# A change to a kernel

A Trainium2 kernel in raw Bass. Each change is traced through the code before it is run; then its result is given, and at the end why.

## The inputs

From the reference program:

~~~python
kernel_name = 'mk_lm_tower_d1_tok_ids256_r4_009238'
~~~

The reference program's inputs, by name, type and shape:

~~~text
x: int32 [8, 512]
L0_tok_base_embeddings: float32 [8000, 64]
L0_tok_rule_transform: float32 [100, 64, 64]
L0_tok_token_rules: int32 [8000]
L0_attn_Q: float32 [8, 32, 64]
L0_attn_K: float32 [8, 32, 64]
L0_attn_VO: float32 [8, 64, 64]
L0_ffn_Wg: float32 [64, 8]
L0_ffn_bg: float32 [8]
L0_ffn_bias: float32 [8]
L0_ffn_W1: float32 [8, 64, 128]
L0_ffn_b1: float32 [8, 128]
L0_ffn_W2: float32 [8, 128, 64]
L0_ffn_b2: float32 [8, 64]
~~~

## The kernel

This version passes the check below. Parts that the changes do not touch are left out, as marked.

~~~python
from contextlib import ExitStack
from itertools import chain
import numpy as np
import concourse.bass as bass
from concourse import mybir
COPIES = 8
def shape_constants():
    p = np.arange(128)
    eye = np.eye(128)
    before = (p[:, None] < p[None, :]).astype(np.float64)
    ramp = np.broadcast_to(p[None, :], (128, 128))
    cols = np.stack([p, p + 128], axis=1)
    c = np.arange(8)
    earlier = np.broadcast_to((c[None, :] < c[:, None]).reshape(1, 64), (128, 64))
    copy = (p % COPIES)[:, None]
    return np.concatenate([eye, before, ramp, cols, earlier, copy], axis=1).astype(np.float32)
def packed_weights(Q, K, VO, Wg, bg, gbias, W1, b1, W2, b2):
    H, R, D = Q.shape
    NE, _, HID = W1.shape
# ... lines 20 to 23 left out
    vo = np.zeros((2, D, H // 2, 2, D), np.float32)
    row0 = np.zeros((2, D, H // 2, D), np.float32)
    for hh in range(2):
# ... lines 27 to 33 left out
def lm_tower_kernel(nc, ids_in, table, rules, weights, consts, out, dims):
    F32, F32R, BF16, I32 = mybir.dt.float32, mybir.dt.float32r, mybir.dt.bfloat16, mybir.dt.int32
    ALU, ACT, AX = mybir.AluOpType, mybir.ActivationFunctionType, mybir.AxisListType
    B, T, VOCAB, D, NR, H, R, NE, HID = dims
    ROW = table.shape[1]
    J = T // 128
    NC = B * J
    QC = 8
    NQ = NC // QC
    TS = 64
# ... lines 44 to 46 left out
    SPAN = ((0, FIRST), (FIRST, NC))
    NG = [-(-(NR + ((hi - lo) * 128 - 1) // TS) // GT) for lo, hi in SPAN]
    BASE = (0, NG[0])
    TOTAL = NG[0] + NG[1]
# ... lines 51 to 53 left out
    XNR, XAR = 2, 3
    NE_IN = 8
    AHEAD = 3
    WARM = 10
    NPAIR = H // 2
# ... lines 59 to 64 left out
    with ctx:
        def sb(name, shape, dt=F32):
            return ctx.enter_context(nc.sbuf_tensor(name, shape, dt))
        def sem(name):
            return ctx.enter_context(nc.semaphore(name))
        bank = [ctx.enter_context(nc.psum_tensor(f"bank{i}", [128, 512], F32)) for i in range(8)]
        emb_sorted = [nc.dram_tensor(f"emb_sorted{i}", (NG[i] * 512, D), F32, kind="Internal").ap() for i in range(2)]
        y_sorted = [nc.dram_tensor(f"y_sorted{i}", (NG[i] * 512, D), F32, kind="Internal").ap() for i in range(2)]
        NPROB = 4
        cst = sb("cst", [128, 387 + QC * QC])
        ident, before_f, ramp_f, part_f = cst[:, 0:128], cst[:, 128:256], cst[:, 256:384], cst[:, 384:386]
        copy_f = cst[:, 386 + QC * QC:387 + QC * QC]
        earlier = cst[:, 386:386 + QC * QC].rearrange("p (c k) -> p c k", k=QC)
        before = sb("before", [128, 128], BF16)
# ... lines 79 to 87 left out
        w2_f = parts[2].rearrange("p (e d) -> p e d", e=NE)
        b1_f, b2_f, wg_f = parts[3], parts[4], parts[5]
# ... lines 90 to 92 left out
        w1_h = sb("w1_h", [128, NE * HID], F32R)
        w1_l = sb("w1_l", [128, NE * HID], F32R)
        wg_h = sb("wg_h", [128, NE], F32R)
        wg_l = sb("wg_l", [128, NE], F32R)
        ones_r = sb("ones_r", [32, 128], F32R)
        ones_f = sb("ones_f", [128, 128])
        hbuf = sb("hbuf", [128, NC, D])
        xn = sb("xn", [128, XNR, J, 2, D])
        xn2 = sb("xn2", [128, J, 2, D])
        xa = sb("xa", [128, XAR, J, D])
        pos = sb("pos", [128, NC], I32)
        mark = sb("mark", [1, 1])
        xs = sb("xs", [128, 2, 512], F32R)
# ... lines 106 to 109 left out
        ctxT = sb("ctxT", [128, 2, NPAIR, 512])
        srow = sb("srow", [8, 512])
        rsum = sb("rsum", [128, J, 2, NPAIR])
        ln_c = sb("ln_c", [128, J, D])
        ln_q = sb("ln_q", [128, J, D])
        ln_s = sb("ln_s", [128, 8, J])
        gt = sb("gt", [128, 8, J, NE])
        gs = sb("gs", [128, 8, J])
        gi = sb("gi", [128, NE])
        comb = sb("comb", [128, J, NE])
        r_sb = sb("r_sb", [128, NR * D])
        hid = r_sb[:, 0:NE * 512].rearrange("p (e n) -> p e n", n=512)
        vtmp = r_sb[:, NE * 512:NE * 512 + 16 * D].rearrange("p (i n) -> p i n", i=2)
# ... lines 123 to 126 left out
        e_in = sb("e_in", [128, NE_IN, 4 * D])
        y_out = sb("y_out", [TS, 4, GT * D])
        eT = sb("eT", [128, 2, 512])
        with ExitStack() as part:
# ... lines 131 to 134 left out
            def tb(name, shape, dt=F32):
                return part.enter_context(nc.sbuf_tensor(name, shape, dt))
# ... lines 137 to 149 left out
        with ExitStack() as part:
            qs = part.enter_context(nc.sbuf_tensor("qs", [97, 2, H, 512], F32R))
            ks = part.enter_context(nc.sbuf_tensor("ks", [97, 2, H, 512], F32R))
            prob = part.enter_context(nc.sbuf_tensor("prob", [128, NPROB, 2, 512], F32))
        names = """scatters_issued xa_set xn2_ready stack_0 stack_1 stack_2 stack_3 cst_in ids_in
            rules_in w_in zero_set zeroed_0 zeroed_1 ids_ok oh_ok cons_ok rz_ok ranked pos_ok trule_ok trowed trow_ok
            scattered_0 scattered_1 eT_ps eT_ok y_ps y_ok xn_ready xa_ready w_h ones_ok w_ok xT_ps x_hi xs_ready
# ... lines 157 to 193 stand in the diff
        def proj_at(nb):
            return {1: ((0, 2), (0, 2), (0, 3), (0, 3)), 2: ((0, 14), (0, 14), (0, 15), (0, 15))}.get(
# ... lines 196 to 203 stand in the diff
                todo.append(("mt", b, 1))
            if k in BACK and 0 <= b - 3 < B:
                todo.append(("back", b - 3, BACK.index(k)))
            todo += [("xT", nb, 0) for nb in range(B) if x_at(nb) == (b, k)]
            todo += [("proj", nb, i) for nb in range(B) for i in range(4) if proj_at(nb)[i] == (b, k)]
            if k == XT2 and 0 <= b - 2 < B:
                todo.append(("xT2", b - 2, 0))
            if k == RT and 0 <= b - 1 < B:
                todo.append(("rt", b - 1, 0))
            if k == GATE and 0 <= b - 2 < B:
                todo.append(("gate", b - 2, 0))
            if k == MT[0] and 0 <= b + 1 < B:
                todo.append(("mt", b + 1, 0))
            if k in VO_STEPS and 0 <= b - 1 < B:
                todo.append(("vo", b - 1, VO_STEPS.index(k)))
            if 0 <= b - 2 < B:
                todo += [("up", b - 2, e) for e in range(NE) if UP[e] == k]
                todo += [("down", b - 2, p) for p in range(3) if DOWN[p] == k]
            for g in range(TOTAL - BASE[1] + 1):
                if R_AT[g] == (b, k):
# ... lines 224 to 237 stand in the diff
            if kind == "rule":
                eng.wait_ge(S["y_ok"], b + 1)
            if kind == "mt":
                eng.wait_ge(S["negm_ready"], 2 * b + i + 1)
# ... lines 242 to 251 left out
            if kind == "gate":
                eng.wait_ge(S["gate_used"], b + 1)
            if kind == "up":
                eng.wait_ge(S["relu_done"], NE * b + i + 1)
            if kind == "down":
# ... lines 257 to 272 stand in the diff
        def load_pair(eng, n):
            i = n >= NP0
            g, at_ = PAIRS[n][0] - BASE[i], 2 * n % NE_IN
            w = len(PAIRS[n])
            eng.dma_start(e_in[:, at_:at_ + w, :], es[i][:, g:g + w, :]).then_inc(e_in_sem[i][n % (NE_IN // 2)], 16)
# ... lines 278 to 289 left out
        def _(sp):
# ... lines 291 to 310 left out
            def stack(b, g):
# ... lines 312 to 318 left out
                for s, src in enumerate((qk_h, qk_h, qk_l) if b else ()):
                    sp.dma_start(ks[32 * s:32 * s + 32, b % 2, 2 * g:2 * g + 2, :].bitcast(F32),
                                 src[32 * g:32 * g + 32, 2:4, :].bitcast(F32)).then_inc(S[f"stack_{g}"], 16)
            def max_row(b, half):
                sp.wait_ge(S["negm_ready"], 2 * b + half + 1)
# ... lines 324 to 331 stand in the diff
                    for hh in range(2):
                        sp.dma_start(srow[4 * hh:4 * hh + 4, :], ctxT[64 * hh:64 * hh + 1, (b - 1) % 2, :, :]).then_inc(S["srow_in"], 16)
                    sp.wait_ge(S["srow_in"], 32 * b)
                if 0 <= b + 1 < B:
# ... lines 336 to 340 left out
                if 0 <= b + 2 < B:
                    stack(b + 2, 0)
                    stack(b + 2, 1)
                if 1 <= b and b + 1 < B:
# ... lines 345 to 355 stand in the diff
            def fetch(chunks):
                for c in chunks:
                    nc.gpsimd.indirect_dma_start(etok[:, c, :], None, table,
# ... lines 359 to 407 left out
            def fold(a_, done, ready):
                nonlocal n
                _, b, i = a_
# ... lines 411 to 413 left out
                src = v
                width = 4 * D
                at = 0
                while width >= D:
                    nc.gpsimd.tensor_tensor(a[:, at:at + width], src[:, 0:width], src[:, width:2 * width], ALU.add).then_inc(S["pool_chain"], 1)
                    n += 1
                    pool.wait_ge(S["pool_chain"], n)
                    src = a[:, at:at + width]
                    at += width
                    width //= 2
                nc.gpsimd.tensor_tensor(hbuf[:, c, :], hbuf[:, c, :], src, ALU.add).then_inc(S[ready], 1)
            for b in range(-2, B + 1):
                if 2 <= b + 2 < B:
# ... lines 427 to 435 stand in the diff
            act.wait_ge(S["zero_set"], 1)
            for i, parts in enumerate((3, 4)):
                if i:
# ... lines 439 to 455 left out
            for b in range(-2, B + 1):
                for k in range(16):
# ... lines 458 to 463 left out
                    step = 16 * b + k + 1
                    for u in (2 * step, 2 * step + 1):
                        if 0 <= u < 32 * B:
                            act.wait_ge(S["st_ps"], u + 1)
                            if step >= NPROB:
# ... lines 469 to 475 stand in the diff
                            act.wait_ge(S["vo_ps"], J * (b - 1))
                            act.wait_ge(S["srow_in"], 32 * (b - 1))
                        nc.scalar.copy(ctxT[:, b % 2, pair, :], bank[5][:]).then_inc(S["ctx_copied"], 1)
                    for a in aux_at(b, k):
                        kind, ab, i = a
# ... lines 481 to 486 left out
                        if kind == "rule":
                            act.wait_ge(S["y_ps"], ab + 1)
                            store_sent(act, ab - 4)
                            nc.scalar.copy(y_out[:, ab % 4, :], ring(a)[0:TS, :]).then_inc(S["y_ok"], 1)
                        if kind == "xT":
                            act.wait_ge(S["xT_ps"], ab + 1)
                            if ab >= 1:
                                act.wait_ge(S["proj_ps"], 4 * ab)
# ... lines 495 to 512 stand in the diff
                                for g in range(4):
                                    act.wait_ge(S[f"stack_{g}"], 96 * ab)
                            nc.scalar.copy(qk_h[:, i, :], ring(a)[:]).then_inc(S["qk_hi"], 1)
                        if kind == "mt":
# ... lines 517 to 524 left out
        def _(dve):
            V = nc.vector
            linked = [0]
            def link(ins):
                linked[0] += 1
                ins.then_inc(S["dve_chain"], 1)
                dve.wait_ge(S["dve_chain"], linked[0])
# ... lines 532 to 549 left out
            def look(i, q):
                c0, c1 = q * QC, (q + 1) * QC
                lo = SPAN[i][0]
                rf, rt = rule[:, 0, c0:c1], rule[:, 1, c0:c1]
# ... lines 554 to 603 left out
            def run(steps):
                for _ in steps:
                    pass
# ... lines 607 to 621 left out
            for g in range(NG[0]):
# ... lines 623 to 625 left out
                if 5 <= g < 9 or g >= 11:
                    next(later, None)
            run(later)
            starts(1)
# ... lines 630 to 650 stand in the diff
                link(V.tensor_scalar(s_[5].bitcast(I32), s_[4].bitcast(I32), -1.0, float(0x5F3759DF), ALU.mult, ALU.add))
                for i in range(3):
                    if i == 1:
                        yield
                    link(V.scalar_tensor_tensor(s_[6], s_[5], -0.5, s_[5], ALU.mult, ALU.mult))
                    link(V.tensor_tensor(s_[7], s_[6], s_[3], ALU.mult))
                    link(V.scalar_tensor_tensor(s_[5], s_[7], 1.5, s_[5], ALU.add, ALU.mult))
                yield
# ... lines 659 to 678 stand in the diff
                link(V.tensor_tensor(l, l, bg_f[:, 1, :].unsqueeze(1).to_broadcast(w3), ALU.add))
                def pick(l_, m_, i_, oh_):
                    link(V.tensor_reduce(m_, l_, AX.X, ALU.max))
                    link(V.tensor_tensor(eq, l_, over_e(m_), ALU.is_equal))
# ... lines 683 to 690 left out
                V.tensor_tensor(dd, m2, m1, ALU.subtract).then_inc(S["gd_ready"], 1)
                yield
                dve.wait_ge(S["ge_ready"], b + 1)
                link(V.tensor_scalar(w2_, ee, 1.0, None, ALU.add))
                link(V.reciprocal(w1_, w2_))
# ... lines 696 to 702 stand in the diff
            for b in range(-2, B + 1):
                if b == -2:
                    run(layernorm(0, "xn_ready"))
                for k in range(16):
# ... lines 707 to 722 stand in the diff
                        dve.wait_ge(S["s_ps"], n + 1)
                        if nb >= 1 and u % 16 == 0:
                            dve.wait_ge(S["mt_ps"], 2 * nb - 1 + u // 16)
                        V.tensor_reduce(mx[:, u // 16, u % 16:u % 16 + 1], bank[3 + n % 2][:], AX.X, ALU.max).then_inc(S["mx_done"], 1)
                    for a in aux_at(b, k):
                        kind, ab, i = a
                        if kind == "xT":
                            dve.wait_ge(S["x_hi"], ab + 1)
                            lo_rows = xs[64:128, 0, :]
# ... lines 732 to 746 stand in the diff
                            dve.wait_ge(S["qk_hi"], 4 * ab + i + 1)
                            V.tensor_tensor(qk_l[:, i, :], ring(a)[:], qk_h[:, i, :].bitcast(F32), ALU.subtract).then_inc(S["qk_lo"], 1)
# ... lines 749 to 762 stand in the diff
        @block.tensor
        def _(pe):
            M = nc.tensor.matmul
            pe.wait_ge(S["cons_ok"], 2)
            def count(i, q):
                lo, hi = SPAN[i]
# ... lines 769 to 771 left out
                for c in range(q * QC, (q + 1) * QC):
                    M(bank[4][:, 0:NR], before[:], oh[:, c - lo, :], start=c == lo, stop=c == hi - 1)
                    last = M(bank[5][:, 0:NR], ones_bf[:], oh[:, c - lo, :], start=c == lo, stop=c == hi - 1)
# ... lines 775 to 791 left out
            def turn(g, out_):
# ... lines 793 to 795 left out
                for i in range(2):
                    last = nc.tensor.transpose(out_[:, i * 128:(i + 1) * 128], e_in[:, at_, 2 * i * D:2 * (i + 1) * D], ident)
                last.then_inc(S["eT_ps"], 1)
            def apply(g, out_):
                pe.wait_ge(S["eT_ok"], g + 1)
                for s in range(GT):
                    col = s % 2 * 256 + s % 4 // 2 * 128 + s // 4 * TS
                    at_ = tile_at[g][s]
                    last = M(out_[0:TS, s * D:(s + 1) * D], eT[:, g % 2, col:col + TS],
# ... lines 805 to 828 left out
            def aux(a):
                kind, b, i = a
                out_ = ring(a)
# ... lines 832 to 836 left out
                if kind == "rT":
                    columns(b)
                    turn(b, out_)
# ... lines 840 to 848 stand in the diff
                    M(out_[:], wqk_h[:, i, :], xs[:, 0, :], start=True, stop=False)
# ... lines 850 to 883 stand in the diff
                    last.then_inc(S["vo_ps"], 1)
            for b in range(-2, B + 1):
                for k in range(16):
# ... lines 887 to 899 stand in the diff
                    def score_tile():
                        if not todo:
                            return
# ... lines 903 to 906 left out
                        if n >= 2:
                            pe.wait_ge(S["mx_done"], n - 1)
                        M(bank[3 + n % 2][:], qs[0:96, nb % 2, h, tt * 128:(tt + 1) * 128], ks[0:96, nb % 2, h, :],
# ... lines 910 to 928 stand in the diff
def kernel(**inputs):
    import concourse.bacc as bacc
    from concourse.bass_utils import run_bass_kernel_spmd
# ... lines 932 to 948 left out
    experts, _, hidden = weights[5 + 1].shape
    lm_tower_kernel(nc, *args, out, (batch, seq, vocab, width, rules.shape[0], heads, rank, experts, hidden))
    return run_bass_kernel_spmd(nc, [arrays], core_ids=[0]).results[0]["out"]
~~~

## The check

Each version is built for the chip and then run in the instruction-level simulator with its race detector on. The run must end, and the outputs must be finite and agree with the reference within bounds. A version can fail by a data race, a semaphore race, a deadlock, NaN or inf, wrong values, a read of memory that it has not written, or a refusal by the build. The simulator fills memory that was never written with NaN and refuses most reads of bytes that still belong to an earlier tile. The race detector takes semaphore waits and drains, with what follows from them, as order. Queue order serves between TensorE's matmuls and transposes, except in the row-tile case below; on another engine it does not order a compute instruction's write after an earlier compute instruction's read, whatever the distance. It also counts as data races, when nothing orders them, two engines on one PSUM bank and 32-partition quadrant, reads included; two matmuls from different row tiles of one tiling mode into one bank and quadrant; and two Pool instructions in which different Q7 cores both read or both write the same 16 partitions, the cores being counted from each operand's start partition. A wait on an engine's compute instruction covers its earlier compute instructions. Most reads of SBUF or PSUM bytes last written under another tensor's name are refused, padding included.

## Change 1, to the kernel above

~~~diff
--- before.py
+++ after.py
@@ -157,37 +157,53 @@
             xT2_ps x2_hi xs2_ready proj_ps qk_hi qk_lo ks_one s_ps mx_done mt_ps negm_ready m_in
             st_ps exp_done pv_done ctx_copied srow_in rt_ps rsum_ready vo_ps vo_used h1_ready
             gate_ps gate_used gd_ready ge_ready up_ps relu_done dn_ps dn_ok bk_ps bk_used h2_ready
-            out_done dve_chain pool_chain""".split()
+            h1_last h2_last out_done dve_chain pool_chain""".split()
         S = {n: sem(n) for n in names}
         e_got = [sem(f"e_got{q}") for q in range(NQ)]
         e_in_sem = [[sem(f"e_in{i}_{n}") for n in range(NE_IN // 2)] for i in range(2)]
         y_loaded = [sem(f"y_loaded{b}") for b in range(B)]
         y_out_sem = [[sem(f"y_out{i}_{n}") for n in range(4)] for i in range(2)]
-        RING = 2
         XT, PROJ, MT, RT, VO_STEPS = 4, (5, 6, 7, 8), (13, 5), 6, (9, 11, 13, 14)
         XT2, GATE, UP, DOWN, BACK = 7, 8, (9, 10, 11, 12, 13, 14, 15, 15), (12, 15, 15), (1, 2, 3, 4)
-        def last_products(k):
-            def down(b):
-                return [("down", b, p) for p in range(NE // 2)]
+        LAST = B - 1
+        HALF = J // 2
+        HW = HALF * 128
+        def tiles_of(f):
+            return (0, J) if f < LAST else ((f - LAST) * HALF, (f - LAST + 1) * HALF)
+        def pass_of(b, i):
+            return b if b < LAST else LAST + i // HALF
+        def last_stage(k):
+            def up(f, experts):
+                return [("up", f, e) for e in experts]
+            def down(f, pairs=range(NE // 2)):
+                return [("down", f, p) for p in pairs]
             def back(b, tiles):
                 return [("back", b, j) for j in tiles]
-            def up(b, experts):
-                return [("up", b, e) for e in experts]
-            def vo(i):
-                return [("vo", B - 1, i)]
-            return {0: [("down", B - 3, 3), ("xT2", B - 2, 0)],
-                    1: back(B - 3, (0, 1)) + [("gate", B - 2, 0)],
-                    2: back(B - 3, (2, 3)) + [("rt", B - 1, 0)],
-                    3: up(B - 2, (0,)) + vo(0) + up(B - 2, (1,)),
-                    4: vo(1) + up(B - 2, (2, 3)),
-                    5: vo(2) + up(B - 2, (4,)),
-                    6: vo(3) + up(B - 2, (5,)),
-                    7: up(B - 2, (6, 7)),
-                    8: down(B - 2) + back(B - 2, (0, 1)),
-                    9: back(B - 2, (2, 3)),
-                    10: [("xT2", B - 1, 0), ("gate", B - 1, 0)],
-                    11: up(B - 1, (0, 1)), 12: up(B - 1, (2, 3)), 13: up(B - 1, (4, 5)), 14: up(B - 1, (6, 7)),
-                    15: down(B - 1) + back(B - 1, range(J))}[k]
+            return {0: down(LAST - 3, (3,)),
+                    1: back(LAST - 3, (0,)) + [("rt", LAST - 1, 0)],
+                    2: back(LAST - 3, (1,)) + [("vo", LAST - 1, 0)],
+                    3: back(LAST - 3, (2,)) + [("vo", LAST - 1, 1), ("xT2", LAST - 2, 0)],
+                    4: back(LAST - 3, (3,)) + [("vo", LAST - 1, 2), ("gate", LAST - 2, 0)],
+                    5: [("mt", LAST, 1)] + up(LAST - 2, (0,)) + [("vo", LAST - 1, 3)] + up(LAST - 2, (1,)) + [("pick", LAST - 2, 0)],
+                    6: up(LAST - 2, (2, 3, 4)) + [("weigh", LAST - 2, 0), ("norm", LAST - 1, 0)],
+                    7: up(LAST - 2, (5, 6, 7)) + [("pick", LAST - 2, 1)],
+                    8: down(LAST - 2, (0, 1, 2)),
+                    9: down(LAST - 2, (3,)) + [("xT2", LAST - 1, 0)] + back(LAST - 2, (0,)),
+                    10: back(LAST - 2, (1, 2, 3)) + [("gate", LAST - 1, 0)],
+                    11: up(LAST - 1, (0, 1, 2)) + [("pick", LAST - 1, 0)],
+                    12: up(LAST - 1, (3, 4, 5)) + [("weigh", LAST - 1, 0)],
+                    13: up(LAST - 1, (6, 7)) + [("vo", LAST, 0), ("rt", LAST, 0), ("vo", LAST, 1), ("pick", LAST - 1, 1)],
+                    14: down(LAST - 1),
+                    15: back(LAST - 1, (0, 1)) + [("norm", LAST, 0)]}[k]
+        def ending():
+            f = LAST
+            return ([("back", f - 1, 2), ("xT2", f, 0), ("back", f - 1, 3), ("vo", f, 2), ("vo", f, 3), ("gate", f, 0), ("rt", f + 1, 0),
+                     ("fold", f, 2), ("fold", f, 3)]
+                    + [("up", f, e) for e in range(NE)] + [("norm", f + 1, 0)] + [("down", f, p) for p in range(NE // 2)]
+                    + [("xT2", f + 1, 0), ("pick", f, 0), ("weigh", f, 0), ("pick", f, 1), ("back", f, 0), ("back", f, 1), ("gate", f + 1, 0)]
+                    + [("up", f + 1, e) for e in range(NE)] + [("pick", f + 1, 0), ("weigh", f + 1, 0), ("pick", f + 1, 1)]
+                    + [("down", f + 1, p) for p in range(NE // 2)]
+                    + [("back", f, 2), ("fold", f, 2 + J), ("back", f, 3), ("fold", f, 3 + J)])
         R_AT = [(-1, 14), (-1, 15)] + [(0, g // 3) for g in range(18)]
         def x_at(nb):
             return {1: (0, 2), 2: (0, 13)}.get(nb, (nb - 2, XT))
@@ -196,8 +212,10 @@
                 nb, [(nb - 2, k) for k in PROJ])
         def aux_at(b, k):
             todo = []
+            if b == LAST:
+                return last_stage(k)
             if b == B:
-                return last_products(k)
+                return [] if k else ending()
             if k == 0 and 0 <= b - 3 < B:
                 todo.append(("down", b - 3, 3))
             if k == MT[1] and 0 <= b < B:
@@ -224,14 +242,24 @@
                     todo += [("rT", BASE[1] + g, 0)] if g < NG[1] else []
                     todo += [("rule", BASE[1] + g - 1, 0)] if g else []
             return todo
-        order = [a for b in range(-2, B + 1) for k in range(16) for a in aux_at(b, k)]
+        order = [a for b in range(-2, B + 1) for k in range(16) for a in aux_at(b, k)
+                 if a[0] not in ("norm", "pick", "weigh", "fold")]
         slot = {a: n for n, a in enumerate(order)}
+        three, six = slot["up", LAST - 2, 2], slot["back", LAST - 1, 2]
+        place_of = [6 + n % 2 if n < three else (6, 7, 4)[n % 3] if n < six else (6, 7, 4, 0, 1, 2)[n % 6]
+                    for n in range(len(order))]
         def ring(a):
-            return bank[6 + slot[a] % RING]
+            return bank[place_of[slot[a]]]
         def drained(eng, a):
-            n = slot[a] - RING
-            if n < 0:
+            here = place_of[slot[a]]
+            users = [n for n in range(slot[a]) if place_of[n] == here]
+            if not users:
+                if here == 4:
+                    eng.wait_ge(S["mx_done"], 32 * B)
+                if here < 3:
+                    eng.wait_ge(S["exp_done"], 32 * B)
                 return
+            n = users[-1]
             kind, b, i = order[n]
             if kind == "rT":
                 eng.wait_ge(S["eT_ok"], b + 1)
@@ -257,16 +285,34 @@
                 eng.wait_ge(S["dn_ok"], NE // 2 * b + i + 1)
             if kind == "back":
                 eng.wait_ge(S["bk_used"], J * b + i + 1)
-        sums = [a for a in order if a[0] in ("vo", "back")]
+        def at_once(a):
+            return a[1] == LAST and a[2] >= HALF
+        sums = [a for a in order if a[0] in ("vo", "back") and not at_once(a)]
         term = {a: n for n, a in enumerate(sums)}
         def folded(eng, a):
-            if term[a] >= 2:
+            if not at_once(a) and term[a] >= 2:
                 kind, b, i = sums[term[a] - 2]
                 eng.wait_ge(S["h1_ready" if kind == "vo" else "h2_ready"], J * b + i + 1)
         def s_units(b, k):
             nb, kk = divmod(16 * b + k + LEAD, 16)
             return [(nb, 2 * kk), (nb, 2 * kk + 1)] if 0 <= nb < B else []
-        gate_exps = [(b + 2, 15) for b in range(B - 2)] + [(B, 5), (B, 14)]
+        gate_exps = [(b + 2, 15) for b in range(B - 3)]
+        def scored(u):
+            ub, r = divmod(u, 32)
+            k = r // 2
+            if ub < LAST:
+                return ub, r // 8, r // 2 % 4, None
+            return ub, k // 8 * 2 + k // 2 % 2, k % 2 * 2 + r % 2, k // 4 % 2
+        def summed(n):
+            return bank[5 if n < 2 else (3, 5)[n % 2]]
+        def x2_of(f):
+            return xs[:, 1, :] if f < LAST else xs[:, 0, (f - LAST) * HW:(f - LAST + 1) * HW]
+        def hid_of(f):
+            if f < LAST:
+                return hid
+            if f == LAST:
+                return e_in[:].rearrange("p g n -> p (g n)").rearrange("p (e n) -> p e n", n=HW)
+            return ctxT[:, (LAST - 1) % 2].rearrange("p q t -> p (q t)").rearrange("p (e n) -> p e n", n=HW)
         NST = 3
         es = [t.rearrange("(g p s) d -> p g (s d)", p=128, s=4) for t in emb_sorted]
         ys = [t.rearrange("(g h m s) d -> g m h (s d)", h=2, m=TS, s=4) for t in y_sorted]
@@ -324,8 +370,11 @@
                 sp.dma_start(qs[96:97, b % 2, 4 * half:4 * half + 4, :].rearrange("o h (t n) -> o (h t) n", n=128).bitcast(F32),
                              negm[:, half, :].bitcast(F32)).then_inc(S["m_in"], 16)
                 sp.wait_ge(S["m_in"], 32 * b + 16 * half + 16)
-            for b in range(-2, B + 1):
-                if 0 <= b - 1 < B:
+            def put(b, lo, hi):
+                sp.dma_start(out[b].rearrange("(p j) d -> p j d", j=J)[:, lo:hi, :],
+                             hbuf[:, b * J + lo:b * J + hi, :]).then_inc(S["out_done"], 16)
+            for b in range(-2, B):
+                if 0 <= b - 1 < LAST:
                     sp.wait_ge(S["ctx_copied"], NPAIR * b)
                     if b >= 2:
                         sp.wait_ge(S["rt_ps"], b - 1)
@@ -345,11 +394,26 @@
                     max_row(b + 1, 0)
                 if 0 <= b + 2 < B:
                     stack(b + 2, 2)
-                for done in range(B - 3, B) if b == B else range(b - 3, b - 2) if b >= 3 else ():
-                    sp.wait_ge(S["h2_ready"], J * (done + 1))
-                    sp.dma_start(out[done].rearrange("(p j) d -> p j d", j=J),
-                                 hbuf[:, done * J:(done + 1) * J, :]).then_inc(S["out_done"], 16)
-            sp.wait_ge(S["out_done"], 16 * B)
+                if 3 <= b < B:
+                    sp.wait_ge(S["h2_ready"], J * (b - 2))
+                    put(b - 3, 0, J)
+            def half_row(th):
+                sp.wait_ge(S["ctx_copied"], NPAIR * LAST + (6, 8)[th])
+                sp.wait_ge(S["rt_ps"], LAST)
+                for hh in range(2):
+                    sp.dma_start(srow[4 * hh:4 * hh + 4, th * HW:(th + 1) * HW],
+                                 ctxT[64 * hh:64 * hh + 1, LAST % 2, :, th * HW:(th + 1) * HW]).then_inc(S["srow_in"], 16)
+            half_row(0)
+            sp.wait_ge(S["h2_ready"], J * (LAST - 1))
+            put(LAST - 2, 0, J)
+            half_row(1)
+            sp.wait_ge(S["h2_ready"], J * LAST)
+            put(LAST - 1, 0, J)
+            sp.wait_ge(S["h2_ready"], J * LAST + HALF)
+            put(LAST, 0, HALF)
+            sp.wait_ge(S["h2_last"], HALF)
+            put(LAST, HALF, J)
+            sp.wait_ge(S["out_done"], 16 * (B + 1))
         @block.gpsimd
         def _(pool):
             pool.wait_ge(S["ids_ok"], 1)
@@ -427,9 +491,9 @@
                     values(b + 2)
                 for k in range(16):
                     for a in aux_at(b, k):
-                        if a[0] == "vo":
+                        if a[0] == "vo" and not at_once(a):
                             fold(a, "vo_used", "h1_ready")
-                        if a[0] == "back":
+                        if a[0] == "back" and not at_once(a):
                             fold(a, "bk_used", "h2_ready")
         @block.scalar
         def _(act):
@@ -469,7 +533,13 @@
                                 act.wait_ge(S["pv_done"], step - NPROB + 1)
                             nc.scalar.activation(prob[:, step % NPROB, u % 2, :], bank[u % NST][:], ACT.Exp,
                                                  scale=SC).then_inc(S["exp_done"], 1)
-                    if k % 4 == 3 and 0 <= b < B:
+                    if b == LAST and k % 2:
+                        n, th, pair = k // 2, k // 4 % 2, k // 8 * 2 + k // 2 % 2
+                        act.wait_ge(S["pv_done"], 16 * b + k + 1)
+                        act.wait_ge(S["vo_ps"], J * (b - 1))
+                        act.wait_ge(S["srow_in"], 32 * (b - 1))
+                        nc.scalar.copy(ctxT[:, b % 2, pair, th * HW:(th + 1) * HW], summed(n)[:, 0:HW]).then_inc(S["ctx_copied"], 1)
+                    if k % 4 == 3 and 0 <= b < LAST:
                         pair = k // 4
                         act.wait_ge(S["pv_done"], 16 * b + k + 1)
                         if b >= 2:
@@ -495,18 +565,30 @@
                             nc.scalar.copy(xs[:, 0, :], ring(a)[:]).then_inc(S["x_hi"], 1)
                         if kind == "xT2":
                             act.wait_ge(S["xT2_ps"], ab + 1)
-                            if ab >= 1:
+                            if 1 <= ab < LAST:
                                 act.wait_ge(S["up_ps"], NE * ab)
-                            nc.scalar.copy(xs[:, 1, :], ring(a)[:]).then_inc(S["x2_hi"], 1)
+                            if ab >= LAST:
+                                act.wait_ge(S["proj_ps"], 4 * B)
+                            x2 = x2_of(ab)
+                            nc.scalar.copy(x2, ring(a)[:, 0:x2.shape[1]]).then_inc(S["x2_hi"], 1)
+                        if kind == "weigh":
+                            lo, hi = tiles_of(ab)
+                            act.wait_ge(S["gd_ready"], ab + 1)
+                            nc.scalar.activation(gs[:, 5, lo:hi], gs[:, 4, lo:hi], ACT.Exp).then_inc(S["ge_ready"], 1)
                         if kind == "down":
                             act.wait_ge(S["dn_ps"], NE // 2 * ab + i + 1)
-                            nc.scalar.activation(hid[:, 2 * i, :], ring(a)[:], ACT.Identity, bias=b2_f[:, i:i + 1]).then_inc(S["dn_ok"], 1)
+                            nc.scalar.activation(hid_of(ab)[:, 2 * i, :], ring(a)[:, 0:x2_of(ab).shape[1]], ACT.Identity, bias=b2_f[:, i:i + 1]).then_inc(S["dn_ok"], 1)
                         if kind == "up":
                             u = NE * ab + i
                             act.wait_ge(S["up_ps"], u + 1)
-                            if ab >= 1:
+                            if 1 <= ab < LAST:
                                 act.wait_ge(S["bk_ps"], J * ab)
-                            nc.scalar.activation(hid[:, i, :], ring(a)[:], ACT.Relu, bias=b1_f[:, i:i + 1]).then_inc(S["relu_done"], 1)
+                            if ab == LAST:
+                                act.wait_ge(S["eT_ps"], TOTAL)
+                            if ab > LAST:
+                                act.wait_ge(S["vo_ps"], J * LAST)
+                                act.wait_ge(S["srow_in"], 32 * LAST)
+                            nc.scalar.activation(hid_of(ab)[:, i, :], ring(a)[:, 0:x2_of(ab).shape[1]], ACT.Relu, bias=b1_f[:, i:i + 1]).then_inc(S["relu_done"], 1)
                         if kind == "proj":
                             act.wait_ge(S["proj_ps"], 4 * ab + i + 1)
                             if ab >= 1:
@@ -630,21 +712,24 @@
             slots(1, 1)
             slots(1, 2)
             def layernorm(b, done):
+                f, lo, hi = b, 0, J
                 if done == "xn_ready":
                     dve.wait_ge(y_loaded[b], 16 * J)
                 else:
-                    dve.wait_ge(S["h1_ready"], J * (b + 1))
-                h4 = hbuf[:, b * J:(b + 1) * J, :]
-                wide = [128, J, D]
-                s_ = [ln_s[:, i, :] for i in range(8)]
+                    b, (lo, hi) = min(f, LAST), tiles_of(f)
+                    dve.wait_ge(S["h1_last" if f > LAST else "h1_ready"], hi - lo if f > LAST else J * b + hi)
+                h4 = hbuf[:, b * J + lo:b * J + hi, :]
+                wide = [128, hi - lo, D]
+                c4, q4 = ln_c[:, lo:hi, :], ln_q[:, lo:hi, :]
+                s_ = [ln_s[:, i, lo:hi] for i in range(8)]
                 link(V.tensor_reduce(s_[0], h4, AX.X, ALU.add))
                 link(V.tensor_scalar(s_[1], s_[0], 1.0 / D, None, ALU.mult))
                 yield
-                link(V.tensor_tensor(ln_c[:], h4, s_[1].unsqueeze(2).to_broadcast(wide), ALU.subtract))
+                link(V.tensor_tensor(c4, h4, s_[1].unsqueeze(2).to_broadcast(wide), ALU.subtract))
                 yield
-                link(V.tensor_tensor(ln_q[:], ln_c[:], ln_c[:], ALU.mult))
+                link(V.tensor_tensor(q4, c4, c4, ALU.mult))
                 yield
-                link(V.tensor_reduce(s_[2], ln_q[:], AX.X, ALU.add))
+                link(V.tensor_reduce(s_[2], q4, AX.X, ALU.add))
                 link(V.tensor_scalar(s_[3], s_[2], 1.0 / D, EPS, ALU.mult, ALU.add))
                 link(V.tensor_scalar(s_[4].bitcast(I32), s_[3].bitcast(I32), 1, None, ALU.logical_shift_right))
                 yield
@@ -659,20 +744,23 @@
                 if done == "xn_ready" and b >= XNR:
                     dve.wait_ge(S["xT_ps"], b + 1 - XNR)
                     dve.wait_ge(S["xa_ready"], b + 1 - XNR)
-                if done == "xn2_ready" and b >= 1:
-                    dve.wait_ge(S["xT2_ps"], b)
-                V.tensor_tensor(xn[:, b % XNR] if done == "xn_ready" else xn2[:], ln_c[:].unsqueeze(2).to_broadcast([128, J, 2, D]),
-                                s_[5].unsqueeze(2).unsqueeze(3).to_broadcast([128, J, 2, D]), ALU.mult).then_inc(S[done], 1)
+                if done == "xn2_ready" and f >= 1:
+                    dve.wait_ge(S["xT2_ps"], min(f, LAST))
+                both = [128, hi - lo, 2, D]
+                V.tensor_tensor(xn[:, b % XNR] if done == "xn_ready" else xn2[:, lo:hi], c4.unsqueeze(2).to_broadcast(both),
+                                s_[5].unsqueeze(2).unsqueeze(3).to_broadcast(both), ALU.mult).then_inc(S[done], 1)
             def gate(b, logits):
                 dve.wait_ge(S["gate_ps"], b + 1)
-                l, eq, cand, oh1, l2, oh2, t1, t2 = (gt[:, i, :, :] for i in range(8))
-                m1, i1, m2, i2, dd, ee, w1_, w2_ = (gs[:, i, :] for i in range(8))
-                w3 = [128, J, NE]
+                lo, hi = tiles_of(b)
+                n = hi - lo
+                l, eq, cand, oh1, l2, oh2, t1, t2 = (gt[:, i, lo:hi, :] for i in range(8))
+                m1, i1, m2, i2, dd, ee, w1_, w2_ = (gs[:, i, lo:hi] for i in range(8))
+                w3 = [128, n, NE]
                 ramp3 = ramp_f[:, 0:NE].unsqueeze(1).to_broadcast(w3)
                 gi3 = gi[:].unsqueeze(1).to_broadcast(w3)
                 def over_e(v):
                     return v.unsqueeze(2).to_broadcast(w3)
-                V.tensor_tensor(l, logits[:, 0:J * NE].rearrange("p (j e) -> p j e", e=NE),
+                V.tensor_tensor(l, logits[:, 0:n * NE].rearrange("p (j e) -> p j e", e=NE),
                                 bg_f[:, 0, :].unsqueeze(1).to_broadcast(w3), ALU.add).then_inc(S["gate_used"], 1)
                 dve.wait_ge(S["gate_used"], b + 1)
                 yield
@@ -696,7 +784,9 @@
                 link(V.tensor_tensor(w2_, ee, w1_, ALU.mult))
                 link(V.tensor_tensor(t1, oh1, over_e(w1_), ALU.mult))
                 link(V.tensor_tensor(t2, oh2, over_e(w2_), ALU.mult))
-                link(V.tensor_tensor(comb[:], t1, t2, ALU.add))
+                link(V.tensor_tensor(comb[:, lo:hi, :], t1, t2, ALU.add))
+            def scaled(a):
+                return prob[:, 0, a[2] % HALF, :] if at_once(a) else vtmp[:, term[a] % 2, :]
             gating = iter(())
             norms = []
             N_AT = {1: (0, 0), 2: (0, 10), 3: (0, 14)}
@@ -707,16 +797,13 @@
                     if (b, k) == (-2, 9):
                         slots(1, 3)
                         tile_rules(1)
-                    if k == 0 and 0 <= b - 2 < B - 2:
+                    if k == 0 and 0 <= b - 2 < LAST - 1:
                         norms.append(layernorm(b - 2, "xn2_ready"))
                     norms += [layernorm(nb, "xn_ready") for nb in range(1, B) if N_AT.get(nb, (nb - 3, 8)) == (b, k)]
-                    for _ in range((4 if k < 3 else 2) if b == 0 else 1):
+                    for _ in range((4 if k < 3 else 2) if b == 0 else 3 if b == LAST else 1):
                         while norms and next(norms[0], norms) is norms:
                             norms.pop(0)
-                    if (b, k) in ((B - 1, 15), (B, 9)):
-                        for _ in layernorm(B - 2 if b < B else B - 1, "xn2_ready"):
-                            pass
-                    if k == 0 or k in ((9, 10, 11, 12) if b < B else (2, 3, 4, 5, 7, 11, 12, 13, 14, 15)):
+                    if k == 0 and b < B or k in (9, 10, 11, 12) and b < LAST:
                         next(gating, None)
                     for nb, u in s_units(b, k):
                         n = 32 * nb + u
@@ -732,15 +819,28 @@
                             V.tensor_tensor(lo_rows, ring(a)[64:128, :], lo_rows.bitcast(F32), ALU.subtract).then_inc(S["xs_ready"], 1)
                         if kind == "xT2":
                             dve.wait_ge(S["x2_hi"], ab + 1)
-                            lo_rows = xs[64:128, 1, :]
-                            V.tensor_tensor(lo_rows, ring(a)[64:128, :], lo_rows.bitcast(F32), ALU.subtract).then_inc(S["xs2_ready"], 1)
+                            x2 = x2_of(ab)
+                            lo_rows = x2[64:128, :]
+                            V.tensor_tensor(lo_rows, ring(a)[64:128, 0:x2.shape[1]], lo_rows.bitcast(F32), ALU.subtract).then_inc(S["xs2_ready"], 1)
+                        if kind == "norm":
+                            run(layernorm(ab, "xn2_ready"))
+                        if kind == "pick":
+                            for _ in gating if i else range(4):
+                                if not i:
+                                    next(gating)
+                        if kind == "fold":
+                            t = prob[:, 0, i % HALF, :]
+                            c = J * ab + i % J
+                            link(V.tensor_reduce(ln_q[:, i % J, :], t.rearrange("p (g d) -> p d g", d=D), AX.X, ALU.add))
+                            V.tensor_tensor(hbuf[:, c, :], hbuf[:, c, :], ln_q[:, i % J, :], ALU.add).then_inc(
+                                S["h2_last" if i >= J else "h1_last"], 1)
                         if kind == "gate":
                             gating = gate(ab, ring(a))
                             next(gating)
                         if kind == "back":
                             dve.wait_ge(S["bk_ps"], J * ab + i + 1)
                             folded(dve, a)
-                            V.tensor_tensor(vtmp[:, term[a] % 2, :].rearrange("p (e d) -> p e d", d=D),
+                            V.tensor_tensor(scaled(a).rearrange("p (e d) -> p e d", d=D),
                                             ring(a)[:].rearrange("p (e d) -> p e d", d=D),
                                             comb[:, i, :].unsqueeze(2).to_broadcast([128, NE, D]), ALU.mult).then_inc(S["bk_used"], 1)
                         if kind == "proj":
@@ -749,14 +849,15 @@
                         if kind == "rt":
                             dve.wait_ge(S["rt_ps"], ab + 1)
                             if ab >= 1:
-                                dve.wait_ge(S["vo_used"], J * ab)
-                            V.reciprocal(rsum[:].rearrange("p j t q -> p (j t q)"), ring(a)[:, 0:8 * J]).then_inc(S["rsum_ready"], 1)
+                                dve.wait_ge(S["vo_used"], J * min(ab, LAST))
+                            lo, hi = tiles_of(ab)
+                            V.reciprocal(rsum[:, lo:hi].rearrange("p j t q -> p (j t q)"), ring(a)[:, lo * 8:hi * 8]).then_inc(S["rsum_ready"], 1)
                         if kind == "vo":
                             n = J * ab + i
                             dve.wait_ge(S["vo_ps"], n + 1)
-                            dve.wait_ge(S["rsum_ready"], ab + 1)
+                            dve.wait_ge(S["rsum_ready"], pass_of(ab, i) + 1)
                             folded(dve, a)
-                            V.tensor_tensor(vtmp[:, term[a] % 2, :].rearrange("p (q t e) -> p t q e", t=2, e=D),
+                            V.tensor_tensor(scaled(a).rearrange("p (q t e) -> p t q e", t=2, e=D),
                                             ring(a)[:].rearrange("p (q t e) -> p t q e", t=2, e=D),
                                             rsum[:, i, :, :].unsqueeze(3).to_broadcast([128, 2, NPAIR, D]),
                                             ALU.mult).then_inc(S["vo_used"], 1)
@@ -840,9 +941,10 @@
                 if kind == "rule":
                     apply(b, out_)
                 if kind in ("xT", "xT2"):
-                    for j in range(J):
+                    lo, hi = (0, J) if kind == "xT" else tiles_of(b)
+                    for j in range(lo, hi):
                         tile_ = xn[:, b % XNR, j] if kind == "xT" else xn2[:, j]
-                        last = nc.tensor.transpose(out_[:, j * 128:(j + 1) * 128], tile_.rearrange("p t d -> p (t d)"), ident)
+                        last = nc.tensor.transpose(out_[:, (j - lo) * 128:(j - lo + 1) * 128], tile_.rearrange("p t d -> p (t d)"), ident)
                     last.then_inc(S[kind + "_ps"], 1)
                 if kind == "proj":
                     pe.wait_ge(S["xs_ready"], b + 1)
@@ -850,34 +952,40 @@
                     M(out_[:], wqk_l[:, i, :], xs[:, 0, :], start=False, stop=True).then_inc(S["proj_ps"], 1)
                 if kind == "gate":
                     pe.wait_ge(S["xs2_ready"], b + 1)
-                    for j in range(J):
+                    lo, hi = tiles_of(b)
+                    for j in range(hi - lo):
                         o = out_[:, j * NE:(j + 1) * NE]
-                        M(o, xs[:, 1, j * 128:(j + 1) * 128], wg_h[:], start=True, stop=False)
-                        last = M(o, xs[:, 1, j * 128:(j + 1) * 128], wg_l[:], start=False, stop=True)
+                        M(o, x2_of(b)[:, j * 128:(j + 1) * 128], wg_h[:], start=True, stop=False)
+                        last = M(o, x2_of(b)[:, j * 128:(j + 1) * 128], wg_l[:], start=False, stop=True)
                     last.then_inc(S["gate_ps"], 1)
                 if kind == "up":
-                    M(out_[:], w1_h[:, i * HID:(i + 1) * HID], xs[:, 1, :], start=True, stop=False)
-                    M(out_[:], w1_l[:, i * HID:(i + 1) * HID], xs[:, 1, :], start=False, stop=True).then_inc(S["up_ps"], 1)
+                    x2 = x2_of(b)
+                    o = out_[:, 0:x2.shape[1]]
+                    M(o, w1_h[:, i * HID:(i + 1) * HID], x2, start=True, stop=False)
+                    M(o, w1_l[:, i * HID:(i + 1) * HID], x2, start=False, stop=True).then_inc(S["up_ps"], 1)
                 if kind == "down":
                     pe.wait_ge(S["relu_done"], NE * b + 2 * i + 2)
                     for t in range(2):
-                        last = M(out_[64 * t:64 * t + 64, :], w2_f[:, 2 * i + t, :], hid[:, 2 * i + t, :], start=True, stop=True)
+                        last = M(out_[64 * t:64 * t + 64, 0:x2_of(b).shape[1]], w2_f[:, 2 * i + t, :], hid_of(b)[:, 2 * i + t, :],
+                                 start=True, stop=True)
                     last.then_inc(S["dn_ps"], 1)
                 if kind == "back":
-                    pe.wait_ge(S["dn_ok"], NE // 2 * (b + 1))
+                    f = pass_of(b, i)
+                    j = i - tiles_of(f)[0]
+                    pe.wait_ge(S["dn_ok"], NE // 2 * (f + 1))
                     for p in range(NE // 2):
-                        last = nc.tensor.transpose(out_[:, p * 128:(p + 1) * 128], hid[:, 2 * p, i * 128:(i + 1) * 128], ident)
+                        last = nc.tensor.transpose(out_[:, p * 128:(p + 1) * 128], hid_of(f)[:, 2 * p, j * 128:(j + 1) * 128], ident)
                     last.then_inc(S["bk_ps"], 1)
                 if kind == "mt":
                     pe.wait_ge(S["mx_done"], 32 * b + 16 * (i + 1))
                     nc.tensor.transpose(out_[0:4 * J, 0:128], mx[:, i, :], ident).then_inc(S["mt_ps"], 1)
                 if kind == "rt":
                     pe.wait_ge(S["srow_in"], 32 * (b + 1))
-                    for j in range(J):
+                    for j in range(*tiles_of(b)):
                         last = nc.tensor.transpose(out_[:, j * 8:(j + 1) * 8], srow[:, j * 128:(j + 1) * 128], ident[0:8, 0:8])
                     last.then_inc(S["rt_ps"], 1)
                 if kind == "vo":
-                    pe.wait_ge(S["ctx_copied"], NPAIR * (b + 1))
+                    pe.wait_ge(S["ctx_copied"], NPAIR * (b + 1) if b < LAST else NPAIR * LAST + (6, 8)[i // HALF])
                     for pair in range(NPAIR):
                         last = M(out_[:, pair * 128:(pair + 1) * 128], ctxT[:, b % 2, pair, i * 128:(i + 1) * 128],
                                  vo_blk[:, pair, :, :].rearrange("p t e -> p (t e)"), start=True, stop=True)
@@ -887,13 +995,19 @@
                     step = 16 * b + k + 1
                     for u in (2 * step, 2 * step + 1):
                         if 0 <= u < 32 * B:
-                            ub, pair, ut, hh = u // 32, u // 8 % 4, u // 2 % 4, u % 2
-                            h = 2 * pair + hh
-                            pe.wait_ge(S["m_in"], 32 * ub + 16 * (h // 4 + 1))
+                            ub, pair, ut, th = scored(u)
+                            pe.wait_ge(S["m_in"], 32 * ub + 16 * (pair // 2 + 1))
                             if u >= NST:
                                 pe.wait_ge(S["exp_done"], u - NST + 1)
-                            M(bank[u % NST][:], ks[:, ub % 2, h, ut * 128:(ut + 1) * 128], qs[:, ub % 2, h, :],
-                              start=True, stop=True).then_inc(S["st_ps"], 1)
+                            keys = ks[:, ub % 2, :, ut * 128:(ut + 1) * 128]
+                            if th is None:
+                                h = 2 * pair + u % 2
+                                last = M(bank[u % NST][:], keys[:, h, :], qs[:, ub % 2, h, :], start=True, stop=True)
+                            else:
+                                for hh in range(2):
+                                    last = M(bank[u % NST][:, hh * HW:(hh + 1) * HW], keys[:, 2 * pair + hh, :],
+                                             qs[:, ub % 2, 2 * pair + hh, th * HW:(th + 1) * HW], start=True, stop=True)
+                            last.then_inc(S["st_ps"], 1)
                     if (b, k) == (-2, 9):
                         rule_row(1)
                     todo = list(s_units(b, k))
@@ -910,19 +1024,33 @@
                           start=True, stop=True).then_inc(S["s_ps"], 1)
                     score_tile()
                     if 0 <= b < B:
-                        pair, ut = k // 4, k % 4
                         pe.wait_ge(S["exp_done"], 32 * b + 2 * k + 2)
                         pe.wait_ge(S["xa_ready"], b + 1)
                         pe.wait_ge(S["trow_ok"], 2)
-                        if ut == 0 and NPAIR * b + pair >= 1:
-                            pe.wait_ge(S["ctx_copied"], NPAIR * b + pair)
-                        for hh in range(2):
-                            last = M(bank[5][64 * hh:64 * hh + 64, :], xa[:, b % XAR, ut, :],
-                                     prob[:, (16 * b + k) % NPROB, hh, :], start=(ut == 0), stop=(ut == J - 1))
+                        step = (16 * b + k) % NPROB
+                        if b < LAST:
+                            pair, ut = k // 4, k % 4
+                            if ut == 0 and NPAIR * b + pair >= 1:
+                                pe.wait_ge(S["ctx_copied"], NPAIR * b + pair)
+                            for hh in range(2):
+                                last = M(bank[5][64 * hh:64 * hh + 64, :], xa[:, b % XAR, ut, :],
+                                         prob[:, step, hh, :], start=(ut == 0), stop=(ut == J - 1))
+                        else:
+                            n = k // 2
+                            if n == 2:
+                                pe.wait_ge(S["mx_done"], 32 * B)
+                            elif k % 2 == 0:
+                                pe.wait_ge(S["ctx_copied"], NPAIR * b + (n if n < 2 else n - 1))
+                            for r in range(2):
+                                ut = k % 2 * 2 + r
+                                for hh in range(2):
+                                    last = M(summed(n)[64 * hh:64 * hh + 64, 0:HW], xa[:, b % XAR, ut, :],
+                                             prob[:, step, r, hh * HW:(hh + 1) * HW], start=(ut == 0), stop=(ut == J - 1))
                         last.then_inc(S["pv_done"], 1)
                     score_tile()
                     for a in aux_at(b, k):
-                        aux(a)
+                        if a in slot:
+                            aux(a)
                     score_tile()
 INPUTS = ['x', 'L0_tok_base_embeddings', 'L0_tok_rule_transform', 'L0_tok_token_rules', 'L0_attn_Q', 'L0_attn_K',
           'L0_attn_VO', 'L0_ffn_Wg', 'L0_ffn_bg', 'L0_ffn_bias', 'L0_ffn_W1', 'L0_ffn_b1', 'L0_ffn_W2', 'L0_ffn_b2']
~~~

### Trace

1. The diff, in order.
 - New semaphores `h1_last`, `h2_last`; `RING` dropped; `last_products` replaced by `last_stage` and `ending()`.
 - `aux_at` switches to them at `b == LAST` and `b == B`.
 - `place_of` spreads the ring over banks 6, 7, then 4, then 0 to 2; `drained` finds the previous user.
 - `at_once`, `scored`, `summed`, `x2_of`, `hid_of`: the last sequence runs in halves, reusing `xs[:, 0]`, `e_in`, `ctxT` and banks 3 and 5.
 - SP: `put`, `half_row`, five output DMAs. Pool: skips `at_once` folds. ACT: half-width ctx copies, `weigh`, new up/down targets.
 - DVE: half layernorm and gate, `norm`, `pick`, `fold`, `scaled` in `prob[:, 0]`.
 - PE: half-width transposes, gate, up, down, back, rt, vo, scores and probability products.

2. Shapes. J = 4, D = 64, NE = 8 and NPAIR = 4 fit the 512-column tiles. B = 4 is taken, so LAST = 3, HALF = 2 and HW = 256. `e_in` holds 8 × 256 = 2048 values and one `ctxT` half holds 4 × 512 = 2048, both equal to NE × HW. All are F32 and no SBUF tensor is added, so space is unchanged.

3. Do the score and sum indices agree at b = 3? `scored` gives, for k = 0..15, th = k//4%2, pair = k//8*2 + k//2%2 and key tile k%2*2 + u%2. The product uses `ut = k % 2 * 2 + r` with `prob[:, step, r, ...]`, and ACT copies with the same th and pair for n = k//2. After n = 5, pairs 0..3 of th 0 are copied, which matches `NPAIR * LAST + 6`; th 1 is complete at 8. The indices agree.

4. Sum banks. n = 0, 1 use bank 5, n = 2 uses bank 3, n = 3 bank 5, n = 4 bank 3. n = 1 waits for copy 0; n = 2 waits `mx_done` 32B, which releases bank 3; n = 3 waits for two copies, so bank 5 is free; n = 4 waits for three, so bank 3 is free. Bank 4's first ring user also waits `mx_done` 32B, and banks 0 to 2 wait `exp_done` 32B. No collision appears here.

5. Could the second `half_row` fill `srow_in` early, making the PE wait for 128 ambiguous? Three whole rows give 96 and half 0 gives 128. Half 1 is issued only after `ctx_copied` reaches 12 + 8. That copy comes at k = 15, behind `pv_done`, and PE issues those products after its `rt` of k = 13, which had already waited for 128. The increments are ordered, and the later `rt` waits for 160.

6. Output counts. `put` runs for sequence 0 at b = 3, then 1, 2 and two halves of 3: five DMAs, 80, equal to `16 * (B + 1)`. `h2_ready` reaches 14 from Pool's folds 0 and 1 of sequence 3, and `h2_last` reaches 2 from DVE. Both final waits can be met.

7. Reused buffers. `xs[:, 0]` is overwritten after `proj_ps` 4B. `e_in` is overwritten after `eT_ps` TOTAL, which covers its transposes. `ctxT[:, 0]` is overwritten after `vo_ps` 12 and `srow_in` 96. The `xn2` half for pass 4 waits `xT2_ps` 3, and its columns are disjoint from pass 3's. Each is closed by the quoted wait.

8. `prob[:, 0, ...]` as DVE scratch. Its last PE read is step 60. The DVE write for `("vo", 3, 2)` waits `vo_ps` 15, a later PE instruction, and PE's own `exp_done` waits cover ACT's writes. Taking over the buffer is ordered.

9. First folds. The ending runs vo 2, vo 3, gate 3, rt 4, fold 2, fold 3 on DVE. A fold reads `t = prob[:, 0, i % HALF, :]`, written by the vo's `V.tensor_tensor(scaled(a)...)` with only `.then_inc(S["vo_used"], 1)`. Is that read ordered? The gate between them does `V.tensor_tensor(l, ...).then_inc(S["gate_used"], 1)` and then `dve.wait_ge(S["gate_used"], b + 1)`. That wait covers both earlier vo instructions, so these two folds are safe, but only because the gate stands between.

10. Second folds. The ending closes with `("back", f, 2), ("fold", f, 2 + J), ("back", f, 3), ("fold", f, 3 + J)`. For back 2, DVE waits `bk_ps` 15; `folded` does nothing since `at_once` is true. Then it writes `prob[:, 0, 0, :]` and increments `bk_used` to 15. Nothing on DVE waits for `bk_used`. The next DVE instruction is the fold's with i = 6: `link(V.tensor_reduce(ln_q[:, i % J, :], t...))`, where t = `prob[:, 0, 0, :]`. `link` places its wait after the reduce, so nothing separates the write from the read.

11. Does the engine's own order close it? The Trainium skill's VectorE page says the pipeline DRAIN does not make a same-engine read-after-write safe, having measured the stale tail of a tile read by the very next operation; a semaphore or an intervening operation removes that. Here the reader is adjacent. The reduce walks 512 elements as d-major groups, so it soon reaches the end of the row that was just written. Back 3 with fold 7 repeats the pattern on `prob[:, 0, 1, :]`, as the wait after fold 6 precedes back 3's write.

12. Anything fatal earlier? Fold's second operation reads `ln_q` behind the link. `norm` for pass 4 waits `h1_last` 2. The pass-4 gate is picked and weighed before back 2, with `comb` linked. `drained` looks backward in the shared order, so the added bank reuse forms no visible cycle. Lines left out hold some waits, such as PE's on `xn2_ready`; they are not judged.

13. Weighing. The bank, `srow` and buffer takeovers are ordered. The unordered pair is DVE's write of `prob[:, 0, 0/1]` by back 2/3 and the adjacent reduce that reads it. It exists on every schedule, since both are neighbours in one queue. The forecast is a data race reported in the ending; stale values would only be its consequence.

Verdict before the run: it fails with a data race (chance of passing: 8 in 100).

### Result

The version deadlocked.

~~~text
DeadlockException: Deadlock detected!
simulate(): machine quiescent with 21 timeline(s) still parked — deadlock:
  core 0 I-1231: parked on SemWait { wait: SyncWait { sync_type: semaphore, id: 157, ant_name: Some("vo_used"), wait_mode: sem_ge_imm, wait_value: Some(29), wait_reg: None }, receive_overhead_ns: 35 }
  core 0 I-2887: parked on SemWait { wait: SyncWait { sync_type: semaphore, id: 165, ant_name: Some("dn_ps"), wait_mode: sem_ge_imm, wait_value: Some(25), wait_reg: None }, receive_overhead_ns: 8 }
[cut]
~~~

## Trying a fix

The waits for `vo_used` 29 and `dn_ps` 25 fit B = 8, not step 2's 4: `("vo", 7, 0)` and `("down", 6, 0)`. The second is ACT's wait in stage 14; whose the first is, the cut message does not tell. In stage 13 the change lists `("vo", LAST, 0)` before `("rt", LAST, 0)`. DVE's vo waits `rsum_ready` 8, but its own later rt supplies the eighth reciprocal. DVE stops, `vo_used` stays 28, and PE's down 0, three ring places after vo 0, likely needs 29. `ending()` repeats the slip: vo 2 needs `rsum_ready` 9 before rt 8. Each rt has to precede its vo; weakening the wait would read unfinished `rsum`. Separately, step 10's unordered fold read lies behind this deadlock; a wait on its producer's count closes it.

~~~diff
--- before.py
+++ after.py
@@ -193,10 +193,10 @@
                     11: up(LAST - 1, (0, 1, 2)) + [("pick", LAST - 1, 0)],
                     12: up(LAST - 1, (3, 4, 5)) + [("weigh", LAST - 1, 0)],
-                    13: up(LAST - 1, (6, 7)) + [("vo", LAST, 0), ("rt", LAST, 0), ("vo", LAST, 1), ("pick", LAST - 1, 1)],
+                    13: up(LAST - 1, (6, 7)) + [("rt", LAST, 0), ("vo", LAST, 0), ("vo", LAST, 1), ("pick", LAST - 1, 1)],
                     14: down(LAST - 1),
                     15: back(LAST - 1, (0, 1)) + [("norm", LAST, 0)]}[k]
         def ending():
             f = LAST
-            return ([("back", f - 1, 2), ("xT2", f, 0), ("back", f - 1, 3), ("vo", f, 2), ("vo", f, 3), ("gate", f, 0), ("rt", f + 1, 0),
+            return ([("back", f - 1, 2), ("xT2", f, 0), ("back", f - 1, 3), ("rt", f + 1, 0), ("vo", f, 2), ("vo", f, 3), ("gate", f, 0),
                      ("fold", f, 2), ("fold", f, 3)]
                     + [("up", f, e) for e in range(NE)] + [("norm", f + 1, 0)] + [("down", f, p) for p in range(NE // 2)]
@@ -832,4 +832,5 @@
                             t = prob[:, 0, i % HALF, :]
                             c = J * ab + i % J
+                            dve.wait_ge(S["bk_used" if i >= J else "vo_used"], c + 1)
                             link(V.tensor_reduce(ln_q[:, i % J, :], t.rearrange("p (g d) -> p d g", d=D), AX.X, ALU.add))
                             V.tensor_tensor(hbuf[:, c, :], hbuf[:, c, :], ln_q[:, i % J, :], ALU.add).then_inc(
~~~

Both reciprocals now precede their users in the shared order. PE's rt 7 waits `srow_in` 256 and rt 8 waits 288, both supplied by SP without needing the vo behind them. The fold waits ask for 31 and 32, counts already issued on DVE. `order` keeps its length, so only ring places permute. The ending never ran, so a takeover or a left-out wait may still fail there; passing is nevertheless more likely than not. Chance of passing: 77 in 100.

The patched version passed the check.

The run confirms that the patched version ends and agrees with the reference; it was not run on a chip. Moving both `rt` entries cures the cycle, at the price that the ending's `vo` 2 and 3 stand behind the second `srow` half. The fold wait orders step 10's read, but was not tested alone; for the `vo` folds it repeats what `gate_used` already covers. That down 0 likely needs 29 rests on left-out lines of `drained`.

## Why change 1 failed

An engine that waits in its own queue for a count that only a later instruction there raises never gets past the wait. The rule comes from the code and from the order of an engine's queue. Before the change `last_products` kept to it: `("rt", B - 1, 0)` stood in step 2 and the first `vo` in step 3.

The scratch read has a rule of its own: on DVE a write must be covered by a wait or an explicit drain before the next instruction reads it. Before the change the scaled rows went to Pool, whose folds are told of them by `vo_used` and `bk_used`.

A chip would hang too. The Trainium skill's page on hangs names unsatisfiable semaphore waits as a cause, and its TensorE page calls the DVE queue strict FIFO.

The trace in hindsight. No step tested `rsum_ready`. Step 9 wrote out the ending as vo 2, vo 3, gate 3, rt 4 and asked only whether the fold's read was ordered. It took for granted that DVE gets through the two `vo` entries. Reading `dve.wait_ge(S["rsum_ready"], pass_of(ab, i) + 1)` beside the list would have shown the self-wait. Step 12's "no visible cycle" looked at bank reuse alone.

Step 2 took B = 4 without support; the message implies 8. So step 5's three whole rows and 96 are seven and 224, its 128 is 256, its 160 is 288 and its 12 + 8 is 28 + 8. The five output DMAs of steps 1 and 6 are nine and step 6's 80 is 144, with `h2_ready` meant to end at 30. The counts of steps 7, 8, 10 and 12 shift likewise: `vo_ps` 12 is 28, `srow_in` 96 is 224, `xT2_ps` 3 is 7, step 60 is 124, `vo_ps`, `bk_ps` and `bk_used` 15 are 31, and pass 4 is pass 8. The balances still hold as totals, but step 6's "Both final waits can be met" is false: DVE stops at `vo` LAST 0, so it never raises `h2_last`.

The race of steps 10 and 11 stands in the code by the checker's rule, but the run stopped before it, so no run reported it. The patched version does not have it, since `dve.wait_ge(S["bk_used" if i >= J else "vo_used"], c + 1)` now separates the write from the reduce.

To carry over. When a change reorders a shared work list that several engines walk, check at each engine that a count which the engine raises itself is raised by earlier instructions in its own queue, from an earlier entry or from earlier in the same one. Where another engine raises the count, follow that engine's waits back and see that none leads round to a count that only a later instruction of the waiting one raises.
